# A change to a kernel

A Trainium2 kernel in raw Bass. Each change is traced through the code before it is run; then its result is given, and at the end why.

## The inputs

From the reference program:

~~~python
kernel_name = 'mk_recurrent_d2_jaxref_r8_6437e5'
~~~

The reference program's inputs, by name, type and shape:

~~~text
L0_attn_hidden_states: float32 [4, 1024, 256]
L0_attn_Wq: float32 [256, 256]
L0_attn_bq: float32 [256]
L0_attn_Wk: float32 [128, 256]
L0_attn_bk: float32 [128]
L0_attn_Wv: float32 [128, 256]
L0_attn_bv: float32 [128]
L0_attn_Wo: float32 [256, 256]
L0_attn_bo: float32 [256]
L0_attn_rand_matrix: float32 [8, 16]
L0_ffn_wg: float32 [8, 256]
L0_ffn_w1: float32 [8, 256, 352]
L0_ffn_w2: float32 [8, 176, 256]
L1_attn_Wq: float32 [256, 256]
L1_attn_bq: float32 [256]
L1_attn_Wk: float32 [256, 256]
L1_attn_bk: float32 [256]
L1_attn_Wv: float32 [256, 256]
L1_attn_bv: float32 [256]
L1_attn_Wo: float32 [256, 256]
L1_attn_bo: float32 [256]
L1_ffn_gate_w: float32 [16, 256]
L1_ffn_expert_gate_up: float32 [16, 352, 256]
L1_ffn_expert_down: float32 [16, 256, 176]
L1_ffn_shared_gate_up: float32 [1408, 256]
L1_ffn_shared_down: float32 [256, 704]
L1_ffn_shared_gate_vec: float32 [1, 256]
~~~

## The kernel

This version passes the check below. Parts that the changes do not touch are left out, as marked.

~~~python
from contextlib import ExitStack, contextmanager
import concourse.bass as bass
from concourse import mybir
F32 = mybir.dt.float32
F32R = mybir.dt.float32r
BF16 = mybir.dt.bfloat16
ALU = mybir.AluOpType
ACT = mybir.ActivationFunctionType
AX = mybir.AxisListType
P = 128
BATCH, SEQ, HID = 4, 1024, 256
TOKENS = BATCH * SEQ
TILES = TOKENS // P
KT = HID // P
CHUNK = 512
CHUNKS = TOKENS // CHUNK
TPC = CHUNK // P
HEADS, D = 16, 16
# ... lines 19 to 22 left out
POS_TILES = SEQ // P
# ... lines 24 to 32 left out
MIDS = -(-SHARED // P)
HALF = MID // 2
WU = 2 * MID
WE = KT * WU + 2 * HID
WT = 2 * KT * P + HID
W0 = HID + 2 * KV_HEADS * D + E0
SLOTS0, SLOTS1 = TOKENS * TOP0 // P + E0 - 1, TOKENS * TOP1 // P + E1 - 1
# ... lines 40 to 46 stand in the diff
ROUNDS = GROUPS * BATCH
SPAN = SEQ // CHUNK
@contextmanager
def phase(nc, shared=None):
    if shared is not None:
        yield shared
# ... lines 53 to 57 left out
def new_semaphore(nc, ctx, name):
# ... lines 59 to 63 left out
        self.eng, self.sem, self.n, self.base = eng, sem, 0, 0
# ... lines 65 to 68 left out
def three_passes(pe, out, w_hi, w_lo, x_hi, x_lo, kt, first=True, last=True, check=False):
# ... lines 70 to 84 left out
def standardise(nc, tag, mean_rstd, statistics, load=None, shared=None):
    LOADS = TILES // 4
    with phase(nc, shared) as (ctx, block):
        def sem(name):
            return new_semaphore(nc, ctx, f"{tag}_{name}")
# ... lines 90 to 113 left out
def split_weights(nc, tag, pairs, loads, scale=(), shared=None):
    with phase(nc, shared) as (ctx, block):
        w_in = new_semaphore(nc, ctx, f"{tag}_w_in")
        hi_done = new_semaphore(nc, ctx, f"{tag}_hi_done")
        lo_done = new_semaphore(nc, ctx, f"{tag}_lo_done")
# ... lines 119 to 137 left out
def in_steps(eng, *stages, tiles=TILES, first=None, beside=None):
    most = max(lag for lag, _ in stages)
    first = first or POS_TILES
# ... lines 141 to 161 left out
def first_attention(nc, x_sb, rows, mean_rstd, xs_dram, logits, w_all, bias, cos, sin, rblk, ident, o_dram, shared=None):
    NQ, NQK = HEADS * D, QK_HEADS * D
    NE = E0
    with phase(nc, shared) as (ctx, block):
        def sem(name):
            return new_semaphore(nc, ctx, f"fa_{name}")
        def sb(name, shape, dt=F32):
            return ctx.enter_context(nc.sbuf_tensor(f"fa_{name}", shape, dt))
        def ps(name, shape, n):
            return [ctx.enter_context(nc.psum_tensor(f"fa_{name}{i}", shape, F32)) for i in range(n)]
# ... lines 172 to 186 left out
        psT, psO = ps("psT", [P, CHUNK], 2), ps("psO", [P, CHUNK], 2)
# ... lines 188 to 196 left out
        def _(sp):
            sp.wait_ge(ones_done, 2)
            def keep(t, i, b):
# ... lines 200 to 216 left out
        def _(dve):
            def normalise(t, i, b):
# ... lines 219 to 223 left out
            def low_half(t, i, b):
# ... lines 225 to 288 left out
        def _(act):
            def high_half(t, i, b):
# ... lines 291 to 294 left out
            def keep_logits(t, i, b):
# ... lines 296 to 406 left out
def route(nc, tag, logits, E, TOP, guard, NT, before, every, tile_ids, pos, wts, te, sig=None, shared=None, arena=None, psR=None):
    T = TILES
    with phase(nc, shared) as (ctx, block):
        def sem(name):
            return new_semaphore(nc, ctx, f"{tag}_{name}")
        def sb(name, shape, dt=F32):
            return ctx.enter_context(nc.sbuf_tensor(f"{tag}_{name}", shape, dt))
# ... lines 414 to 417 left out
        else:
            part = [arena[:, k * T * E:(k + 1) * T * E].rearrange("p (t e) -> p t e", e=E) for k in range(3 + TOP)]
# ... lines 420 to 428 left out
        steps, shifted, exp_done, gate_done, cum_done, prefix_done, rank_done, slots_done = (
            sem(x) for x in ("steps", "shifted", "exp_done", "gate_done", "cum_done", "prefix_done", "rank_done", "slots_done"))
# ... lines 431 to 527 left out
def sparse_experts(nc, tag, E, NT, te, w_hi, w_lo, xs_dram, ys_dram, ident, shared=None):
    XR, YR = 4, 4
    with phase(nc, shared) as (ctx, block):
        def sem(name):
            return new_semaphore(nc, ctx, f"{tag}_{name}")
        def sb(name, shape, dt=F32):
            return ctx.enter_context(nc.sbuf_tensor(f"{tag}_{name}", shape, dt))
        def ps(name):
            return [ctx.enter_context(nc.psum_tensor(f"{tag}_{name}{i}", [P, CHUNK], F32)) for i in range(2)]
# ... lines 537 to 540 left out
        psT, psU, psH, psY = ps("psT"), ps("psU"), ps("psH"), ps("psY")
        (xT_done, xhi_done, xlo_done, up_done, silu_done, h_done, hT_done, hhi_done, hlo_done, down_done, y_out) = (
            sem(x) for x in ("xT_done", "xhi_done", "xlo_done", "up_done", "silu_done", "h_done", "hT_done", "hhi_done", "hlo_done",
                             "down_done", "y_out"))
# ... lines 545 to 562 left out
        def _(pe):
            owners = {}
            def load_owner(t, i, b):
                _, values = nc.values_load_multi_w_load_instructions(te[0:1, t:t + 1], (pe.engine,), min_val=0, max_val=E - 1,
# ... lines 567 to 596 left out
            def down(t, i, b):
# ... lines 598 to 602 left out
                for k in range(2):
                    first = KT * WU + k * HID
# ... lines 605 to 655 left out
def project_beside_experts(nc, tag, o_tile, s_dram, wo_dram, bo_dram, w_dram, E, NT, te, w_hi, w_lo, xs_dram, ys_dram, ident):
    XR, YR, RAW, OB, SB = 4, 4, 2, 2, 4
    LAG, PAIR = 2, TILES // E
# ... lines 659 to 661 left out
    with phase(nc) as (ctx, block):
        def sem(name):
            return new_semaphore(nc, ctx, f"{tag}_{name}")
        def sb(name, shape, dt=F32):
            return ctx.enter_context(nc.sbuf_tensor(f"{tag}_{name}", shape, dt))
        def ps(name):
            return [ctx.enter_context(nc.psum_tensor(f"{tag}_{name}{i}", [P, CHUNK], F32)) for i in range(2)]
# ... lines 669 to 675 left out
        psT, psU, psH, psY = ps("psT"), ps("psU"), ps("psH"), ps("psY")
        wo_in, bo_in, oT_done, oT_out, s_done, s_out, hiw_done, low_done = (
# ... lines 678 to 686 left out
        (xT_done, xhi_done, xlo_done, up_done, silu_done, h_done, hT_done, hhi_done, hlo_done, down_done, y_out) = (
            sem(x) for x in ("xT_done", "xhi_done", "xlo_done", "up_done", "silu_done", "h_done", "hT_done", "hhi_done", "hlo_done",
                             "down_done", "y_out"))
# ... lines 690 to 720 left out
        def _(pe):
            owners = {}
            def load_owner(t, i, b):
                _, values = nc.values_load_multi_w_load_instructions(te[0:1, t:t + 1], (pe.engine,), min_val=0, max_val=E - 1,
# ... lines 725 to 773 left out
            def down(t, i, b):
# ... lines 775 to 778 left out
                for k in range(2):
                    first = KT * WU + k * HID
# ... lines 781 to 796 left out
        def _(act):
# ... lines 798 to 812 left out
            def keep(t):
# ... lines 814 to 830 left out
        def _(dve):
# ... lines 832 to 851 left out
            def beside(n):
                for t in projected(n - 1):
                    dve.wait_ge(s_done, t + 1)
# ... lines 855 to 857 left out
                if n < E:
                    dve.wait_ge(hiw_done, n + 1)
                    dve.tensor_tensor(w_lo[:, n, :], raw[:, n % RAW, :], w_hi[:, n, :].bitcast(F32), ALU.subtract).then_inc(low_done, 1)
            dve.wait_ge(bo_in, 16)
            in_steps(dve, (LAG, x_low), (LAG + 1, gated), (LAG + 2, h_low), (LAG + 3, take), tiles=NT, first=FIRST, beside=beside)
def gather(pool, y_dram, pos, dst, tile, TOP, got):
    for k in range(TOP):
        pool.indirect_dma_start(dst[:, k, :], None, y_dram, bass.IndirectOffsetOnAxis(pos[:, tile, k:k + 1], 0)).then_inc(got, 16)
# ... lines 866 to 872 stand in the diff
        def sem(name):
            return new_semaphore(nc, ctx, f"gp_{name}")
        def sb(name, shape, dt=F32):
            return ctx.enter_context(nc.sbuf_tensor(f"gp_{name}", shape, dt))
        def ps(name, shape, n):
# ... lines 878 to 892 stand in the diff
        qk_stored = [sem(f"qk_stored{i}") for i in range(BUFS)]
        def steps(*stages):
            for n in range(TILES + max(lag for lag, _ in stages)):
                for lag, stage in stages:
                    if lag <= n < TILES + lag:
                        stage(n - lag)
        def columns(XT, t, k=slice(None)):
            return XT[:, k, t // TPC % RING, t % TPC * P:t % TPC * P + P]
# ... lines 901 to 908 stand in the diff
                gather(pool, y_dram, pos, y[:, t % R, :, :], t, TOP0, got[t % R])
# ... lines 910 to 916 stand in the diff
                dve.wait_ge(first_done, t + 1)
                a = c[:, t % BUFS, :]
                dve.scalar_tensor_tensor(a, y[:, t % R, 1, :], wts[:, t, 1:2], a, ALU.mult, ALU.add).then_inc(comb_done, 1)
            def residual(t):
                dve.wait_ge(mul_done, t + 1)
                dve.tensor_tensor(x_sb[:, t, :], s_sb[:, t, :], x_sb[:, t, :], ALU.add).then_inc(sum_done, 1)
                dve.wait_ge(sum_done, t + 1)
# ... lines 924 to 928 left out
            def inverse_root(t):
# ... lines 930 to 933 left out
            def normalise(t):
# ... lines 935 to 938 left out
            def low_half(t):
                dve.wait_ge(hi_done, t + 1)
                dve.tensor_tensor(columns(XT_lo, t), psT[t % 2][:].rearrange("p (k n) -> p k n", k=KT),
                                  columns(XT_hi, t).bitcast(F32), ALU.subtract).then_inc(lo_done, 1)
            def values(t):
                dve.wait_ge(v_done, t + 1)
                if t >= BUFS:
                    dve.wait_ge(v_stored[t % BUFS], t // BUFS * 16)
                dve.tensor_tensor(v_st[:, t % BUFS, :, 0:D], psV[t % 2][:, 0:HID].rearrange("p (h d) -> p h d", d=D),
                                  bias_v[:].rearrange("p (h d) -> p h d", d=D), ALU.add).then_inc(v_out, 1)
            def qk_low_half(k):
                m = k % BUFS
                dve.wait_ge(qkhi_out, k + 1)
                if k >= BUFS:
# ... lines 953 to 960 stand in the diff
            def first(t):
                act.wait_ge(got[t % R], 16 * TOP0 * (t // R + 1))
                if t >= BUFS:
                    act.wait_ge(mul_done, t - BUFS + 1)
                act.activation(c[:, t % BUFS, :], y[:, t % R, 0, :], ACT.Copy, scale=wts[:, t, 0:1]).then_inc(first_done, 1)
            def gate(t):
                act.wait_ge(comb_done, t + 1)
                act.activation(c[:, t % BUFS, :], c[:, t % BUFS, :], ACT.Silu).then_inc(gate_done, 1)
            def root(t):
# ... lines 970 to 973 left out
            def keep_logits(t):
                act.wait_ge(v_done, t + 1)
                act.wait_ge(v_out, t + 1)
                act.activation(logits[:, t, :], psV[t % 2][:, HID:NV], ACT.Copy).then_inc(logits_out, 1)
            def high_half(t):
                act.wait_ge(xT_done, t + 1)
# ... lines 980 to 1000 stand in the diff
            def values_and_logits(t):
                pe.wait_ge(lo_done, t + 1)
                if t >= 2:
                    pe.wait_ge(logits_out, t - 1)
                three_passes(pe, psV[t % 2][:, 0:NV], lambda k: columns(XT_hi, t, k), lambda k: columns(XT_lo, t, k),
                             lambda k: w_vr[0][:, k, :], lambda k: w_vr[1][:, k, :], KT).then_inc(v_done, 1)
            def features(k):
                g, m = divmod(k, QK_TILES)
                if m == 0:
                    pe.wait_ge(lo_done, (g + 1) * TPC)
                if k >= BUFS:
                    pe.wait_ge(qklo_out, k - (BUFS - 1))
                three_passes(pe, psK[m][:], lambda j: w_qk[0][:, j, m * P:(m + 1) * P],
                             lambda j: w_qk[1][:, j, m * P:(m + 1) * P], lambda j: XT_hi[:, j, g % RING, :],
                             lambda j: XT_lo[:, j, g % RING, :], KT).then_inc(qk_done, 1)
            steps((BASE, transpose), (BASE + 1, values_and_logits), (BASE + QK_LAG, features))
        @block.sync
        def _(sp):
            def keep(t):
                sp.wait_ge(sum_done, t + 1)
                sp.dma_start(x1_dram[t], x_sb[:, t, :]).then_inc(x1_stored[t % KEPT], 16)
# ... lines 1022 to 1034 stand in the diff
                first = g % SPAN * CHUNK
                sp.wait_ge(qklo_out, k + 1)
# ... lines 1037 to 1047 stand in the diff
def shared_and_gate(nc, tag, w_dram, xt_dram, y_dram, pos, wts, got, sig, x_dram, s_dram, out_dram, shared=None):
    NM = MIDS
    with phase(nc, shared) as (ctx, block):
        def sem(name):
            return new_semaphore(nc, ctx, f"{tag}_{name}")
        def sb(name, shape, dt=F32):
            return ctx.enter_context(nc.sbuf_tensor(f"{tag}_{name}", shape, dt))
# ... lines 1055 to 1060 stand in the diff
        y = sb("y", [P, R, TOP1, HID])
        c = sb("c", [P, TPC, HID])
        xt, stt = sb("xt", [P, 2, TPC, HID]), sb("stt", [P, 2, TPC, HID])
# ... lines 1064 to 1087 stand in the diff
                    sp.wait_ge(stored[g % 2][q], 16 * (g // 2))
                for src, dst in ((x_dram, xt), (s_dram, stt)):
                    sp.dma_start(dst[:, g % 2, q, :], src[t]).then_inc(g_in[g % 2][q], 16)
            def store(t):
                g, q = divmod(t, TPC)
                sp.wait_ge(sum_done, t + 1)
                sp.dma_start(out_dram[t], xt[:, g % 2, q, :]).then_inc(stored[g % 2][q], 16)
            sp.dma_start(raw[:, 0, :], w_dram[0]).then_inc(w_in[0], 16)
            features(0)
            for w in range(1, NM):
                sp.dma_start(raw[:, w, :], w_dram[w]).then_inc(w_in[w], 16)
            features(1)
            for t in range(2 * TPC):
# ... lines 1101 to 1108 stand in the diff
            for i in range(2):
                for q in range(TPC):
                    sp.wait_ge(stored[i][q], 16 * CHUNKS // 2)
        @block.gpsimd
        def _(pool):
            for t in range(TILES):
                if t >= R:
                    pool.wait_ge(part_done, (t - R + 1) * (TOP1 - 1))
                gather(pool, y_dram, pos, y[:, t % R, :, :], t, TOP1, got[t % R])
        @block.scalar
        def _(act):
# ... lines 1120 to 1125 stand in the diff
                if n >= 2:
                    act.wait_ge(lo_done, n - 1)
                act.activation(h[:, b, :], psG[b][:, :], ACT.Silu).then_inc(silu_done, 1)
            def high(g, j):
                n, b = g * NM + j, (g * NM + j) % 2
                act.wait_ge(h_done, n + 1)
                if n >= 2:
                    act.wait_ge(down_done, n - 1)
                act.activation(h_hi[:, b, :], h[:, b, :], ACT.Copy).then_inc(hi_done, 1)
            def first(t):
                act.wait_ge(got[t % R], 16 * TOP1 * (t // R + 1))
                if t >= TPC:
                    act.wait_ge(mul_done, t - TPC + 1)
                act.activation(c[:, t % TPC, :], y[:, t % R, 0, :], ACT.Copy, scale=wts[:, t, 0:1]).then_inc(first_done, 1)
# ... lines 1140 to 1151 stand in the diff
                    if j >= NM - TPC:
                        first(g * TPC + j - (NM - TPC))
            for q in range(TPC):
                gate((CHUNKS - 1) * TPC + q)
        @block.vector
        def _(dve):
# ... lines 1158 to 1163 stand in the diff
                dve.tensor_tensor(h[:, b, :], h[:, b, :], psU[b][:, :], ALU.mult).then_inc(h_done, 1)
            def low(g, j):
                n, b = g * NM + j, (g * NM + j) % 2
                dve.wait_ge(hi_done, n + 1)
                if n >= 2:
                    dve.wait_ge(down_done, n - 1)
                dve.tensor_tensor(h_lo[:, b, :], h[:, b, :], h_hi[:, b, :].bitcast(F32), ALU.subtract).then_inc(lo_done, 1)
            def parts(t):
                dve.wait_ge(first_done, t + 1)
                a = c[:, t % TPC, :]
                for k in range(1, TOP1):
                    dve.scalar_tensor_tensor(a, y[:, t % R, k, :], wts[:, t, k:k + 1], a, ALU.mult, ALU.add).then_inc(part_done, 1)
                    dve.wait_ge(part_done, t * (TOP1 - 1) + k)
            def collect(t):
                dve.wait_ge(y_done, t // TPC + 1)
                a = c[:, t % TPC, :]
                dve.scalar_tensor_tensor(a, psY[t // TPC % 2][:, t % TPC, :], sig[:, t:t + 1], a, ALU.mult, ALU.add)\
                   .then_inc(comb_done, 1)
            def finish(t):
                g, q = divmod(t, TPC)
                dve.wait_ge(gate_done, t + 1)
                dve.wait_ge(g_in[g % 2][q], 32 * (g // 2 + 1))
                s, x = stt[:, g % 2, q, :], xt[:, g % 2, q, :]
# ... lines 1187 to 1198 stand in the diff
                    if g and j < TPC:
                        finish((g - 1) * TPC + j)
                    if j >= NM - TPC:
                        parts(g * TPC + j - (NM - TPC))
            for q in range(TPC):
                collect((CHUNKS - 1) * TPC + q)
            for q in range(TPC):
                finish((CHUNKS - 1) * TPC + q)
        @block.tensor
        def _(pe):
            def up(g, j):
                n, b = g * NM + j, (g * NM + j) % 2
# ... lines 1211 to 1217 stand in the diff
                    col = lambda k: (half * KT + k) * P
                    ins = three_passes(pe, out[:, :], lambda k: w_hi[:, j, col(k):col(k) + P], lambda k: w_lo[:, j, col(k):col(k) + P],
                                       lambda k: X_hi[:, g % 2, k, :], lambda k: X_lo[:, g % 2, k, :], KT)
                ins.then_inc(up_done, 1)
            def down(g, j):
                n, b = g * NM + j, (g * NM + j) % 2
                pe.wait_ge(lo_done, n + 1)
                if j == 0 and g >= 2:
                    pe.wait_ge(comb_done, (g - 1) * TPC)
                for m in range(TPC):
                    ins = three_passes(pe, psY[g % 2][:, m, :], lambda k: h_hi[:, b, m * P:(m + 1) * P],
                                       lambda k: h_lo[:, b, m * P:(m + 1) * P],
                                       lambda k: w_hi[:, j, 2 * KT * P:WT], lambda k: w_lo[:, j, 2 * KT * P:WT], 1,
                                       first=j == 0 and m % 2 == 0, last=j == NM - 1, check=True)
                ins.then_inc(down_done, 1)
                if j == NM - 1:
                    pe.wait_ge(down_done, n + 1)
                    pe.sem_inc(y_done, 1)
            for n in range(N + 1):
                if n < N:
                    up(*divmod(n, NM))
                if n:
                    down(*divmod(n - 1, NM))
def causal_attention(nc, qk_dram, v_dram, ident, mask_qk, ident_b, m_dram, ao_dram, pos, rows, xs_dram, sent, routing):
    SLOTS, PTS, LAG = 3, 3, 2
    with phase(nc) as (ctx, block):
        def sem(name):
            return new_semaphore(nc, ctx, f"ca_{name}")
        def sb(name, shape, dt=F32):
# ... lines 1247 to 1253 stand in the diff
                 for h0 in range(0, GH, min(CHUNK // w, GH))]
        NU = len(units)
        steps = [(c, kt, max(kt * P - c * CHUNK, 0)) for c in range(SPAN) for kt in range((c + 1) * TPC)]
        NS = len(steps)
        cut_steps = [s for s, (c, kt, _) in enumerate(steps) if kt * P >= c * CHUNK]
        WHOLE, FIRST = 7, NU * 7 // 16
        ahead = [list(range(FIRST + (NU - FIRST) * s // WHOLE, FIRST + (NU - FIRST) * (s + 1) // WHOLE)) if s < WHOLE else
                 list(range(FIRST * (s - WHOLE) // (NS - WHOLE), FIRST * (s - WHOLE + 1) // (NS - WHOLE))) for s in range(NS)]
        assert NS * GH % SLOTS == 0 and NS % PTS == 0
        COPY, TURN, USE = (WHOLE - 1, 2), (WHOLE + 2, 3), (WHOLE + 3, 4)
        last_step = [max(s for s, (c, _, _) in enumerate(steps) if c == cc) for cc in range(SPAN)]
        part = sb("part", [P, SPAN, GH, POS_TILES])
        maxima = sb("maxima", [P, GH, POS_TILES])
        NR = GH * POS_TILES
        m_f, m_hi, m_lo = sb("m_f", [NR, P]), sb("m_hi", [NR, P], F32R), sb("m_lo", [NR, P], F32R)
        OT = sb("OT", [P, CHUNK])
        rsum = sb("rsum", [P, TPC, GH])
        waited = sb("waited", [1, PTS + 1])
        o_sb = sb("o_sb", [P, 2, TPC, GH, D])
        BANKS = 3
        psM = [ctx.enter_context(nc.psum_tensor(f"ca_psM{i}", [P, CHUNK], F32)) for i in range(BANKS)]
        psS = [ctx.enter_context(nc.psum_tensor(f"ca_psS{i}", [P, CHUNK], F32)) for i in range(BANKS)]
# ... lines 1276 to 1284 stand in the diff
        LOADS = 5
        masked, slots_done = routing((ctx, block), PT[:, :, :, :].rearrange("p a h n -> p (a h n)"), psX)
        @block.sync
        def _(sp):
            def pull(n):
                slot = n % SLOTS
                if n >= SLOTS:
                    sp.wait_ge(s_done, (n - SLOTS + 1) * (GH * NS))
                rows = qk_dram[:, :, n, :, :].rearrange("c s (r h) n -> s r c (h n)", h=GH)
                for half in range(2):
                    sp.dma_start(QS[half:P:APART, slot, :, :].rearrange("p h n -> p (h n)").bitcast(F32),
                                 rows[0, :, half:half + 1, :].broadcast_to([D, 2, GH * SEQ])).then_inc(stack_in[slot], 16)
                    sp.dma_start(KS[half:P:APART, slot, :, :].rearrange("p h n -> p (h n)").bitcast(F32), rows[1])\
# ... lines 1298 to 1304 stand in the diff
                    sp.dma_start(m_dram[r], m[:, :].bitcast(F32)).then_inc(m_kept, 16)
                sp.wait_ge(m_kept, n * 32 + 32)
                sp.dma_start(QS[STACK:P, slot, :, :].rearrange("r h n -> r (h n)").bitcast(F32),
                             m_dram.rearrange("r m p -> r (m p)")).then_inc(m_in[slot], 16)
            def output(n, c):
                sp.wait_ge(o_out, n * SPAN + c + 1)
                sp.dma_start(ao_dram[n, c * TPC:(c + 1) * TPC, :, :].rearrange("t p c -> p t c"),
                             o_sb[:, c, :, :, :].rearrange("p t h d -> p t (h d)")).then_inc(ao_stored[c], 16)
            for n in range(SLOTS):
                sp.wait_ge(zeros_done, 2 * n + 2)
                if n < SLOTS - 1:
# ... lines 1316 to 1318 left out
                sp.dma_start(KS[STACK:P, n, :, :].rearrange("r h (c n) -> r (h c) n", n=P).bitcast(F32),
                             one_rows[:, :].unsqueeze(1).broadcast_to([2, GH * POS_TILES, P])).then_inc(ones_done, 16)
# ... lines 1321 to 1333 left out
        def _(pool):
# ... lines 1335 to 1340 left out
            def cuts(n):
                for d, s in enumerate(cut_steps):
                    off = steps[s][2]
# ... lines 1344 to 1358 left out
        def _(dve):
# ... lines 1360 to 1385 left out
            def collect(n, c):
                dve.wait_ge(pv_done, n * NS + last_step[c] + 1)
                dve.tensor_copy(OT[:, :], psO[:, :]).then_inc(ot_out, 1)
            def divide(n, c):
                dve.wait_ge(oT_done, n * SPAN + c + 1)
                o4 = psX[:, :].rearrange("p (q h d) -> p q h d", q=TPC, h=GH)
                dve.reciprocal(rsum[:, :, :], o4[:, :, :, D]).then_inc(sum_done, 1)
                dve.wait_ge(sum_done, n * SPAN + c + 1)
                if n:
                    dve.wait_ge(ao_stored[c], n * 16)
                dve.tensor_tensor(o_sb[:, c, :, :, :], o4[:, :, :, 0:D], rsum[:, :, :].unsqueeze(3).broadcast_to([P, TPC, GH, D]),
                                  ALU.mult).then_inc(o_out, 1)
            def step(n, s):
                todo = [(n + 1 + s // WHOLE, u) for u in ahead[s] if n + 1 + s // WHOLE < ROUNDS]
# ... lines 1400 to 1406 left out
                    collect(n, 0)
                if s == USE[0]:
                    divide(n, 0)
                if s == WHOLE + 1 and n + 1 < ROUNDS:
                    negate(n + 1)
                for k in todo[1:]:
# ... lines 1413 to 1418 stand in the diff
            negate(0)
            for u in range(FIRST):
                unit(1, u)
            for n in range(ROUNDS):
                for s in range(NS):
                    step(n, s)
            collect(ROUNDS - 1, 1)
            divide(ROUNDS - 1, 1)
        @block.scalar
        def _(act):
            def exps(n):
                for s, (c, kt, off) in enumerate(steps):
                    if n * NS + s >= PTS:
                        act.wait_ge(pv_done, n * NS + s - (PTS - 1))
                    for h in range(GH):
                        act.wait_ge(s_done, n * (GH * NS) + GH * s + h + 1)
                        act.activation(PT[:, s % PTS, h, off:CHUNK], psS[(GH * s + h) % BANKS][:, off:CHUNK], ACT.Exp)\
                           .then_inc(exp_done, 1)
# ... lines 1437 to 1439 left out
        def _(pe):
# ... lines 1441 to 1454 left out
            def transpose_maxima(n):
                pe.wait_ge(whole_done, n * 2 + 2)
                if n >= 2:
                    pe.wait_ge(o_out, (n - 1) * SPAN)
                pe.transpose(psX[0:NR, 0:P], maxima[:, :, :].rearrange("p h t -> p (h t)"), ident[:, :]).then_inc(mT_done, 1)
            def scores(n, s, h):
                c, kt, off = steps[s]
                tile, slot = GH * s + h, n % SLOTS
                if tile >= BANKS or n:
                    pe.wait_ge(exp_done, n * (GH * NS) + tile - (BANKS - 1))
                pe.matmul(psS[tile % BANKS][:, off:CHUNK], KS[:, slot, h, kt * P:(kt + 1) * P],
                          QS[:, slot, h, c * CHUNK + off:(c + 1) * CHUNK], start=True, stop=True).then_inc(s_done, 1)
            def values(n, s):
                (c, kt, off), slot = steps[s], n % SLOTS
                if s in cut_steps:
                    pe.wait_ge(cut_done, (n * len(cut_steps) + cut_steps.index(s)) * 2 + 2)
                else:
                    pe.wait_ge(exp_done, n * (GH * NS) + GH * s + GH)
# ... lines 1473 to 1479 stand in the diff
            def transpose_out(n, c):
                pe.wait_ge(ot_out, n * SPAN + c + 1)
                if c == 1:
                    pe.wait_ge(o_out, n * SPAN + 1)
                elif n + 1 < ROUNDS:
                    pe.wait_ge(m_neg, n + 2)
                else:
                    pe.wait_ge(o_out, n * SPAN)
                for q in range(TPC):
                    ins = pe.transpose(psX[:, q * P:(q + 1) * P], OT[:, q * P:(q + 1) * P], ident[:, :])
                ins.then_inc(oT_done, 1)
            def step(n, s):
                todo = [(n + 1 + s // WHOLE, u) for u in ahead[s] if n + 1 + s // WHOLE < ROUNDS]
                for h in range(GH):
# ... lines 1494 to 1496 left out
                for k in todo[GH:]:
# ... lines 1498 to 1501 left out
                    transpose_out(n, 0)
                if s == WHOLE and n + 1 < ROUNDS:
                    transpose_maxima(n + 1)
                if n * NS + s >= LAG:
                    values(*divmod(n * NS + s - LAG, NS))
# ... lines 1507 to 1512 stand in the diff
            pe.wait_ge(stack_in[1], 16 * LOADS)
            for u in range(FIRST):
                unit(1, u)
            for n in range(ROUNDS):
                pe.wait_ge(m_in[n % SLOTS], (n // SLOTS + 1) * 16)
                for s in range(NS):
                    if s == WHOLE and n + 2 < ROUNDS:
                        pe.wait_ge(stack_in[(n + 2) % SLOTS], ((n + 2) // SLOTS + 1) * (16 * LOADS))
                    step(n, s)
            for s in range(NS - LAG, NS):
                values(ROUNDS - 1, s)
            transpose_out(ROUNDS - 1, 1)
def project_out(nc, tag, o_tile, keep, s_dram, ident, wo_dram, bo_dram, scale, E, w_dram, w_hi, w_lo, shared=None):
    with phase(nc, shared) as (ctx, block):
        def sem(name):
            return new_semaphore(nc, ctx, f"{tag}_{name}")
        def sb(name, shape):
            return ctx.enter_context(nc.sbuf_tensor(f"{tag}_{name}", shape, F32))
        BUFS, RAW = 4, 2
# ... lines 1532 to 1538 left out
        psT = [ctx.enter_context(nc.psum_tensor(f"{tag}_psT{i}", [P, HID], F32)) for i in range(2)]
        psS = [ctx.enter_context(nc.psum_tensor(f"{tag}_psS{i}", [P, HID], F32)) for i in range(2)]
        oT_done, oT_out, s_done, s_out, hiw_done, low_done = (
            sem(x) for x in ("oT_done", "oT_out", "s_done", "s_out", "hiw_done", "low_done"))
# ... lines 1543 to 1610 left out
        def _(dve):
            def add_bias(t, i, b):
                dve.wait_ge(s_done, t + 1)
# ... lines 1614 to 1617 left out
            def low(t, i, b):
# ... lines 1619 to 1624 left out
                dve.tensor_tensor(w_lo[:, one, :].rearrange("p a n -> p (a n)"), raw[:, r, :],
                                  w_hi[:, one, :].rearrange("p a n -> p (a n)").bitcast(F32), ALU.subtract).then_inc(low_done, 1)
            dve.wait_ge(bo_in, 16)
            in_steps(dve, (1, add_bias), (0, low))
            dve.wait_ge(low_done, E)
def build(nc, a, out):
    x_v = a["x"].rearrange("(t p) n -> t p n", p=P)
    out_v = out.rearrange("b (t p) n -> (b t) p n", p=P)
    def dram(name, shape):
        return nc.dram_tensor(name, shape, F32, kind="Internal").ap()
# ... lines 1635 to 1645 stand in the diff
        def sb(ctx, name, shape, dt=F32):
            return ctx.enter_context(nc.sbuf_tensor(name, shape, dt))
        ident = sb(top, "ident", [P, P])
        pos = [sb(top, f"pos{n}", [P, TILES, k], mybir.dt.uint32) for n, k in enumerate((TOP0, TOP1))]
        wts = [sb(top, f"wts{n}", [P, TILES, k]) for n, k in enumerate((TOP0, TOP1))]
        te = [sb(top, f"te{n}", [1, s], mybir.dt.int32) for n, s in enumerate((SLOTS0, SLOTS1))]
        sig = sb(top, "sig", [P, TILES])
        sent = [[new_semaphore(nc, top, f"sent{n}_{i}") for i in range(8)] for n in range(2)]
        got = [[new_semaphore(nc, top, f"got{n}_{i}") for i in range(4 + 4 * n)] for n in range(2)]
        def row(ap):
            return ap.rearrange("(a n) -> a n", a=1)
        with ExitStack() as held:
            mean_rstd = sb(held, "mean_rstd", [P, TILES, 2])
            logits = sb(held, "logits", [P, TILES, RW1])
            before, every = sb(held, "before", [P, P]), sb(held, "every", [P, P])
# ... lines 1661 to 1736 left out
def kernel(**inputs):
# ... lines 1738 to 1748 left out
    def in_tiles(gate, up, down):
        pad = MIDS * P - SHARED
        gate, up = (np.concatenate([m, np.zeros((HID, pad), m.dtype)], 1) for m in (gate, up))
# ... lines 1752 to 1789 left out
~~~

## The check

Each version is built for the chip and then run in the instruction-level simulator with its race detector on. The run must end, and the outputs must be finite and agree with the reference within bounds. A version can fail by a data race, a semaphore race, a deadlock, NaN or inf, wrong values, a read of memory that it has not written, or a refusal by the build. The simulator fills memory that was never written with NaN and refuses most reads of bytes that still belong to an earlier tile.

## Change 1, to the kernel above

~~~diff
--- before.py
+++ after.py
@@ -40,7 +40,7 @@
 EMPTY = [-(-s // TILES) for s in (SLOTS0, SLOTS1)]
 GH = 4
 GROUPS = HEADS // GH
-STRIP = 32
+STRIP, VW = 32, D + 1
 QK_TILES = 2 * HID // P
 STACK = P - 2
 APART = 4
@@ -866,7 +866,7 @@
 def gate_and_project(nc, y_dram, pos, wts, got, x_sb, s_sb, x1_dram, mean_rstd, logits, w_qk, w_vr, bias_qk, bias_v, ident,
                      qk_dram, v_dram, xt_dram, shared=None):
     BUFS, RING, KEPT = 4, 3, 8
-    R, BASE, QK_LAG = len(got), 10, 5
+    R, BASE, QK_LAG = len(got), 8, 5
     assert BUFS == TPC == QK_TILES and R == BUFS
     NV = HID + RW1
     with phase(nc, shared) as (ctx, block):
@@ -878,15 +878,16 @@
             return [ctx.enter_context(nc.psum_tensor(f"gp_{name}{i}", shape, F32)) for i in range(n)]
         y, c = sb("y", [P, R, TOP0, HID]), sb("c", [P, BUFS, HID])
         XT_hi, XT_lo = sb("XT_hi", [P, KT, RING, CHUNK], F32R), sb("XT_lo", [P, KT, RING, CHUNK], F32R)
-        v_st = sb("v_st", [P, BUFS, HEADS, STRIP])
+        XT = sb("XT", [P, KT, RING, CHUNK])
+        v_st = sb("v_st", [P, BUFS, HEADS, VW])
         qk_hi, qk_lo = sb("qk_hi", [P, BUFS, CHUNK], F32R), sb("qk_lo", [P, BUFS, CHUNK], F32R)
         psT, psV, psK = ps("psT", [P, HID], 2), ps("psV", [P, CHUNK], 2), ps("psK", [P, CHUNK], BUFS)
         count, aggr_step = tile_statistics(nc, ctx, "ln1", x_sb, mean_rstd)
         (first_done, comb_done, gate_done, mul_done, sum_done, eps_done, root_done, rstd_done, xn_done, xT_done, hi_done, lo_done,
-         v_done, v_out, logits_out, pads_done, qk_done, qkhi_out, qklo_out) = (
+         v_done, v_out, logits_out, pads_done, qk_done, qkhi_out, qklo_out, xT_out) = (
             sem(x) for x in ("first_done", "comb_done", "gate_done", "mul_done", "sum_done", "eps_done", "root_done", "rstd_done",
                              "xn_done", "xT_done", "hi_done", "lo_done", "v_done", "v_out", "logits_out", "pads_done", "qk_done",
-                             "qkhi_out", "qklo_out"))
+                             "qkhi_out", "qklo_out", "xT_out"))
         x1_stored = [sem(f"x1_stored{i}") for i in range(KEPT)]
         saved = [sem(f"saved{i}") for i in range(RING)]
         v_stored = [sem(f"v_stored{i}") for i in range(BUFS)]
@@ -901,8 +902,7 @@
         @block.gpsimd
         def _(pool):
             for b in range(BUFS):
-                pool.memset(v_st[:, b, :, D:D + 1], 1.0).then_inc(pads_done, 1)
-                pool.memset(v_st[:, b, :, D + 1:STRIP], 0.0).then_inc(pads_done, 1)
+                pool.memset(v_st[:, b, :, D:VW], 1.0).then_inc(pads_done, 1)
             def rows(t):
                 if t >= R:
                     pool.wait_ge(comb_done, t - R + 1)
@@ -910,7 +910,7 @@
             def product(t):
                 pool.wait_ge(gate_done, t + 1)
                 pool.tensor_tensor(s_sb[:, t, :], s_sb[:, t, :], c[:, t % BUFS, :], ALU.mult).then_inc(mul_done, 1)
-            steps((0, rows), (4, product))
+            steps((0, rows), (2, product))
         @block.vector
         def _(dve):
             def combine(t):
@@ -953,8 +953,8 @@
                     dve.wait_ge(qk_stored[m], k // BUFS * 32)
                 dve.scalar_tensor_tensor(qk_lo[:, m, :], psK[m][:], bias_qk[:, m:m + 1], qk_hi[:, m, :].bitcast(F32),
                                          ALU.add, ALU.subtract).then_inc(qklo_out, 1)
-            dve.wait_ge(pads_done, 2 * BUFS)
-            steps((7, inverse_root), (BASE, normalise), (BASE + 1, low_half), (2, combine), (BASE + 2, values), (5, residual),
+            dve.wait_ge(pads_done, BUFS)
+            steps((5, inverse_root), (BASE, normalise), (BASE + 1, low_half), (1, combine), (BASE + 2, values), (3, residual),
                   (BASE + QK_LAG + 1, qk_low_half))
         @block.scalar
         def _(act):
@@ -980,21 +980,27 @@
                 g = t // TPC
                 if g >= RING and t % TPC == 0:
                     act.wait_ge(qk_done, (g - RING + 1) * QK_TILES)
-                    act.wait_ge(saved[g % RING], 32 * (g // RING))
                 act.activation(columns(XT_hi, t), psT[t % 2][:].rearrange("p (k n) -> p k n", k=KT), ACT.Copy).then_inc(hi_done, 1)
+            def keep_columns(t):
+                g = t // TPC
+                if g >= RING and t % TPC == 0:
+                    act.wait_ge(saved[g % RING], 16 * (g // RING))
+                act.activation(columns(XT, t), psT[t % 2][:].rearrange("p (k n) -> p k n", k=KT), ACT.Copy).then_inc(xT_out, 1)
             def qk_high_half(k):
                 m = k % BUFS
                 act.wait_ge(qk_done, k + 1)
                 if k >= BUFS:
                     act.wait_ge(qk_stored[m], k // BUFS * 32)
                 act.activation(qk_hi[:, m, :], psK[m][:], ACT.Identity, bias=bias_qk[:, m:m + 1]).then_inc(qkhi_out, 1)
-            steps((2, first), (3, gate), (6, root), (BASE + 2, keep_logits), (BASE, high_half), (BASE + QK_LAG, qk_high_half))
+            steps((1, first), (2, gate), (4, root), (BASE, high_half), (BASE, keep_columns), (BASE + 2, keep_logits),
+                  (BASE + QK_LAG, qk_high_half))
         @block.tensor
         def _(pe):
             def transpose(t):
                 pe.wait_ge(xn_done, t + 1)
                 if t >= 2:
                     pe.wait_ge(lo_done, t - 1)
+                    pe.wait_ge(xT_out, t - 1)
                 for k in range(KT):
                     ins = pe.transpose(psT[t % 2][:, k * P:(k + 1) * P], x_sb[:, t, k * P:(k + 1) * P], ident[:])
                 ins.then_inc(xT_done, 1)
@@ -1022,13 +1028,11 @@
             def save(t):
                 g = t // TPC
                 if t % TPC == TPC - 1:
-                    sp.wait_ge(lo_done, t + 1)
-                    for half, XT in enumerate((XT_hi, XT_lo)):
-                        sp.dma_start(xt_dram[half, g], XT[:, :, g % RING, :].bitcast(F32)).then_inc(saved[g % RING], 16)
+                    sp.wait_ge(xT_out, t + 1)
+                    sp.dma_start(xt_dram[g], XT[:, :, g % RING, :]).then_inc(saved[g % RING], 16)
             def store_v(t):
                 sp.wait_ge(v_out, t + 1)
-                sp.dma_start(v_dram.rearrange("(b g) t p c -> b t p g c", g=GROUPS)[t // POS_TILES, t % POS_TILES],
-                             v_st[:, t % BUFS, :, :].rearrange("p (g h) c -> p g (h c)", g=GROUPS)).then_inc(v_stored[t % BUFS], 16)
+                sp.dma_start(v_dram[t], v_st[:, t % BUFS, :, :].rearrange("p h c -> p (h c)")).then_inc(v_stored[t % BUFS], 16)
             def store_qk(k):
                 (g, m), b = divmod(k, QK_TILES), k // POS_TILES
                 side, rows = m // KT, slice(m % KT * P, m % KT * P + P)
@@ -1037,11 +1041,11 @@
                 for half, st in enumerate((qk_hi, qk_lo)):
                     dst = qk_dram[half, side].rearrange("(b g) r n -> b (g r) n", g=GROUPS)[b, rows, first:first + CHUNK]
                     sp.dma_start(dst, st[:, m, :].bitcast(F32)).then_inc(qk_stored[m], 16)
-            steps((5, keep), (BASE + 2, save), (BASE + 2, store_v), (BASE + QK_LAG + 1, store_qk))
+            steps((3, keep), (BASE + 2, save), (BASE + 2, store_v), (BASE + QK_LAG + 1, store_qk))
             for i in range(KEPT):
                 sp.wait_ge(x1_stored[i], 16 * TILES // KEPT)
             for i in range(RING):
-                sp.wait_ge(saved[i], 32 * len(range(i, CHUNKS, RING)))
+                sp.wait_ge(saved[i], 16 * len(range(i, CHUNKS, RING)))
             for b in range(BUFS):
                 sp.wait_ge(v_stored[b], 16 * TILES // BUFS)
                 sp.wait_ge(qk_stored[b], 32 * TILES // BUFS)
@@ -1055,6 +1059,7 @@
         RAW, R = 6, len(got)
         raw = sb("raw", [P, RAW, WT])
         w_hi, w_lo = sb("w_hi", [P, NM, WT], F32R), sb("w_lo", [P, NM, WT], F32R)
+        X = sb("X", [P, 2, KT, CHUNK])
         X_hi, X_lo = sb("X_hi", [P, 2, KT, CHUNK], F32R), sb("X_lo", [P, 2, KT, CHUNK], F32R)
         h = sb("h", [P, 2, CHUNK])
         h_hi, h_lo = sb("h_hi", [P, 2, CHUNK], F32R), sb("h_lo", [P, 2, CHUNK], F32R)
@@ -1064,24 +1069,21 @@
         psG, psU = ([ctx.enter_context(nc.psum_tensor(f"{tag}_{n}{i}", [P, CHUNK], F32)) for i in range(2)] for n in ("psG", "psU"))
         psY = [ctx.enter_context(nc.psum_tensor(f"{tag}_psY{i}", [P, TPC, HID], F32)) for i in range(2)]
         w_in = [sem(f"w_in{i}") for i in range(RAW)]
-        xt_in = [sem(f"xt_in{i}") for i in range(2)]
+        xt_in = [[sem(f"xt_in{i}_{k}") for k in range(KT)] for i in range(2)]
         g_in, stored = ([[sem(f"{n}{i}_{q}") for q in range(TPC)] for i in range(2)] for n in ("g_in", "stored"))
         (hiw_done, low_done, up_done, silu_done, h_done, hi_done, lo_done, down_done, y_done, first_done, part_done, comb_done,
-         gate_done, mul_done, sum_done) = (sem(x) for x in (
+         gate_done, mul_done, sum_done, xhi_done, xlo_done) = (sem(x) for x in (
              "hiw_done", "low_done", "up_done", "silu_done", "h_done", "hi_done", "lo_done", "down_done", "y_done", "first_done",
-             "part_done", "comb_done", "gate_done", "mul_done", "sum_done"))
+             "part_done", "comb_done", "gate_done", "mul_done", "sum_done", "xhi_done", "xlo_done"))
         N = CHUNKS * NM
         AHEAD = [list(range(3))] + [[j + 2] if j + 2 < NM else [] for j in range(1, NM)]
         @block.sync
         def _(sp):
-            def feature(g, part):
-                half, k = divmod(part, KT)
-                if g >= 2 and part == 0:
-                    sp.wait_ge(up_done, (g - 1) * NM)
-                sp.dma_start((X_hi, X_lo)[half][:, g % 2, k, :].bitcast(F32), xt_dram[half, g, :, k]).then_inc(xt_in[g % 2], 16)
             def features(g):
-                for part in range(2 * KT):
-                    feature(g, part)
+                if g >= 2:
+                    sp.wait_ge(xlo_done, (g - 1) * KT)
+                for k in range(KT):
+                    sp.dma_start(X[:, g % 2, k, :], xt_dram[g, :, k]).then_inc(xt_in[g % 2][k], 16)
             def residual(t):
                 g, q = divmod(t, TPC)
                 if g >= 2:
@@ -1101,8 +1103,8 @@
                 residual(t)
             for g in range(CHUNKS):
                 for t in range(g * TPC, (g + 1) * TPC):
-                    if g + 2 < CHUNKS:
-                        feature(g + 2, t % TPC)
+                    if g + 2 < CHUNKS and t % TPC == 0:
+                        features(g + 2)
                     store(t)
                     if t >= 1 and t + 2 * TPC - 1 < TILES:
                         residual(t + 2 * TPC - 1)
@@ -1120,6 +1122,11 @@
             def weights(w):
                 act.wait_ge(w_in[w], 16)
                 act.activation(w_hi[:, w, :], raw[:, w, :], ACT.Copy).then_inc(hiw_done, 1)
+            def features_high(g, k):
+                act.wait_ge(xt_in[g % 2][k], 16 * (g // 2 + 1))
+                if g >= 2 and k == 0:
+                    act.wait_ge(up_done, (g - 1) * NM)
+                act.activation(X_hi[:, g % 2, k, :], X[:, g % 2, k, :], ACT.Copy).then_inc(xhi_done, 1)
             def tile(g, j):
                 n, b = g * NM + j, (g * NM + j) % 2
                 act.wait_ge(up_done, n + 1)
@@ -1140,12 +1147,16 @@
             def gate(t):
                 act.wait_ge(comb_done, t + 1)
                 act.activation(c[:, t % TPC, :], c[:, t % TPC, :], ACT.Silu).then_inc(gate_done, 1)
+            for k in range(KT):
+                features_high(0, k)
             for g in range(CHUNKS):
                 for j in range(NM):
                     if g == 0:
                         for w in AHEAD[j]:
                             weights(w)
                     tile(g, j)
+                    if g + 1 < CHUNKS and j in (1, 2):
+                        features_high(g + 1, j - 1)
                     if g and j < TPC:
                         gate((g - 1) * TPC + j)
                     high(g, j)
@@ -1158,6 +1169,10 @@
             def weights(w):
                 dve.wait_ge(hiw_done, w + 1)
                 dve.tensor_tensor(w_lo[:, w, :], raw[:, w, :], w_hi[:, w, :].bitcast(F32), ALU.subtract).then_inc(low_done, 1)
+            def features_low(g, k):
+                dve.wait_ge(xhi_done, g * KT + k + 1)
+                dve.tensor_tensor(X_lo[:, g % 2, k, :], X[:, g % 2, k, :], X_hi[:, g % 2, k, :].bitcast(F32), ALU.subtract)\
+                   .then_inc(xlo_done, 1)
             def gated(g, j):
                 n, b = g * NM + j, (g * NM + j) % 2
                 dve.wait_ge(silu_done, n + 1)
@@ -1187,12 +1202,16 @@
                 dve.tensor_tensor(s, s, c[:, q, :], ALU.mult).then_inc(mul_done, 1)
                 dve.wait_ge(mul_done, t + 1)
                 dve.tensor_tensor(x, x, s, ALU.add).then_inc(sum_done, 1)
+            for k in range(KT):
+                features_low(0, k)
             for g in range(CHUNKS):
                 for j in range(NM):
                     if g == 0:
                         for w in AHEAD[j]:
                             weights(w)
                     gated(g, j)
+                    if g + 1 < CHUNKS and j in (2, 3):
+                        features_low(g + 1, j - 2)
                     if g and j < TPC:
                         collect((g - 1) * TPC + j)
                     low(g, j)
@@ -1211,7 +1230,7 @@
                 if g == 0:
                     pe.wait_ge(low_done, j + 1)
                 if j == 0:
-                    pe.wait_ge(xt_in[g % 2], 64 * (g // 2 + 1))
+                    pe.wait_ge(xlo_done, (g + 1) * KT)
                 if n >= 2:
                     pe.wait_ge(h_done, n - 1)
                 for half, out in ((0, psG[b]), (1, psU[b])):
@@ -1247,7 +1266,7 @@
             return ctx.enter_context(nc.sbuf_tensor(f"ca_{name}", shape, dt))
         QS, KS = sb("QS", [P, SLOTS, GH, SEQ], F32R), sb("KS", [P, SLOTS, GH, SEQ], F32R)
         one_rows = sb("one_rows", [2, P])
-        VA = sb("VA", [P, SLOTS, POS_TILES, GH * STRIP])
+        VA = sb("VA", [P, SLOTS, POS_TILES, GH * VW])
         PT = sb("PT", [P, PTS, GH, CHUNK])
         units = [(qt, k0, w, h0, min(CHUNK // w, GH)) for qt in range(POS_TILES)
                  for k0, w in [(k, min(CHUNK, (qt + 1) * P - k)) for k in range(0, (qt + 1) * P, CHUNK)]
@@ -1276,9 +1295,9 @@
         psO = ctx.enter_context(nc.psum_tensor("ca_psO", [P, CHUNK], F32))
         psX = ctx.enter_context(nc.psum_tensor("ca_psX", [P, CHUNK], F32))
         (ones_done, zeros_done, filled, unit_done, unit_out, whole_done, mT_done, m_neg, mhi_done, mlo_done, s_done, exp_done, cut_done, pv_done,
-         ot_out, oT_done, sum_done, o_out, m_kept) = (sem(x) for x in (
+         ot_out, oT_done, sum_done, o_out, m_kept, blank_done) = (sem(x) for x in (
              "ones_done", "zeros_done", "filled", "unit_done", "unit_out", "whole_done", "mT_done", "m_neg", "mhi_done", "mlo_done",
-             "s_done", "exp_done", "cut_done", "pv_done", "ot_out", "oT_done", "sum_done", "o_out", "m_kept"))
+             "s_done", "exp_done", "cut_done", "pv_done", "ot_out", "oT_done", "sum_done", "o_out", "m_kept", "blank_done"))
         stack_in = [sem(f"stack_in{i}") for i in range(SLOTS)]
         m_in = [sem(f"m_in{i}") for i in range(SLOTS)]
         ao_stored = [sem("ao_stored0"), sem("ao_stored1")]
@@ -1298,7 +1317,8 @@
                         .then_inc(stack_in[slot], 16)
                 if n >= SLOTS:
                     sp.wait_ge(pv_done, (n - SLOTS + 1) * NS)
-                sp.dma_start(VA[:, slot, :, :], v_dram[n].rearrange("t p c -> p t c")).then_inc(stack_in[slot], 16)
+                values = v_dram.rearrange("(b t) p (g c) -> b g p t c", t=POS_TILES, g=GROUPS)
+                sp.dma_start(VA[:, slot, :, :], values[n // GROUPS, n % GROUPS]).then_inc(stack_in[slot], 16)
             def maxima_rows(n, slot):
                 sp.wait_ge(mlo_done, n + 1)
                 for r, m in enumerate((m_hi, m_lo)):
@@ -1413,6 +1433,7 @@
                     unit(*k)
                 if s == WHOLE - 1 and n + 1 < ROUNDS:
                     whole(n + 1)
+            dve.memset(psO[:, :], 0.0).then_inc(blank_done, 1)
             for u in range(NU):
                 unit(0, u)
             whole(0)
@@ -1473,7 +1494,7 @@
                 if kt == 0 and (n or c):
                     pe.wait_ge(ot_out, n * SPAN + c)
                 for h in range(GH):
-                    ins = pe.matmul(psO[STRIP * h:STRIP * (h + 1), off:CHUNK], VA[:, slot, kt, STRIP * h:STRIP * (h + 1)],
+                    ins = pe.matmul(psO[STRIP * h:STRIP * h + VW, off:CHUNK], VA[:, slot, kt, VW * h:VW * (h + 1)],
                                     PT[:, s % PTS, h, off:CHUNK], start=kt == 0, stop=s == last_step[c],
                                     tile_position=(0, STRIP * h), skip_group_check=True)
                 ins.then_inc(pv_done, 1)
@@ -1507,6 +1528,7 @@
             pe.wait_ge(masked, 2)
             pe.wait_ge(ones_done, 16 * SLOTS)
             pe.wait_ge(stack_in[0], 16 * LOADS)
+            pe.wait_ge(blank_done, 1)
             for u in range(NU):
                 unit(0, u)
             transpose_maxima(0)
@@ -1635,11 +1657,11 @@
     s1_dram = dram("s1_scratch", [TILES, P, HID])
     o_dram = dram("o_scratch", [BATCH, HEADS, SEQ, D])
     qk_dram = dram("qk_scratch", [2, 2, ROUNDS, GH * D, SEQ])
-    v_dram = dram("v_scratch", [ROUNDS, POS_TILES, P, GH * STRIP])
+    v_dram = dram("v_scratch", [TILES, P, HEADS * VW])
     m_dram = dram("m_scratch", [2, GH * POS_TILES, P])
     ao_dram = dram("ao_scratch", [ROUNDS, POS_TILES, P, GH * D])
     x1_dram = dram("x1_scratch", [TILES, P, HID])
-    xt_dram = dram("xt_scratch", [2, CHUNKS, P, KT, CHUNK])
+    xt_dram = dram("xt_scratch", [CHUNKS, P, KT, CHUNK])
     xs_dram = [dram(f"xs{n}_scratch", [EMPTY[n] * TILES * P, HID]) for n in range(2)]
     ys_dram = [dram(f"ys{n}_scratch", [s * P, HID]) for n, s in enumerate((SLOTS0, SLOTS1))]
     with ExitStack() as top:
~~~

### Trace

1. The diff in order.
   - Constants: `VW = D + 1 = 17`; `BASE` 10 to 8.
   - gate_and_project: new SBUF `XT`, `v_st` narrowed to 17 columns, new semaphore `xT_out`, one memset per buffer with `pads_done` counted to `BUFS`. The lags change on Pool, DVE, ACT and SP, and through `BASE` on PE. `high_half` loses its `saved` wait; `keep_columns` is a new ACT read of `psT`; PE gains a wait on `xT_out`; `save` sends one DMA; `v_dram` has a new layout.
   - shared_and_gate: new `X`, `xt_in` per (slot, k), `xhi_done`/`xlo_done`, and `features_high`/`features_low` replacing loaded halves.
   - causal_attention: `VA` narrowed, `psO` memset with `blank_done`, 17-row matmul output.
   - DRAM scratch: `v_dram` and `xt_dram` reshaped.

2. Do the shorter lags deadlock gate_and_project? Take engine step n.
   - DVE `inverse_root(n-5)` needs `root(n-5)`, ACT step n-1. `combine(n-1)` needs `first(n-1)`, ACT step n, which needs `mul_done` for tile n-5, Pool step n-3. `residual(n-3)` needs `product(n-3)`, Pool step n-1.
   - ACT `gate(n-2)` needs `combine(n-2)`, DVE step n-1. `high_half(n-8)` needs PE `transpose(n-8)` in step n. That needs `normalise(n-8)`, which comes before `combine` in DVE step n.
   - `features(4g)` at PE step 4g+13 needs `lo_done` through tile 4g+3, DVE step 4g+12.
   - Every edge goes to an earlier step or an earlier place in the same step, so there is no cycle in the printed stages. The bodies of `inverse_root`, `normalise` and `root` are left out.

3. Can `x1_stored[t % 8]` have two stores in flight? `keep(t+8)` needs `sum_done`, produced in DVE step t+11, later than `normalise(t)` in step t+8. The interval still covers eight tiles; the wait itself stands in a left-out line.

4. The ring `XT`: `keep_columns(12)`, g=3, waits `saved[0] >= 16`; `save` of g=0 is the only earlier increment on that slot. At g=6 the wait is 32. The final waits are 16 times 3, 3 and 2 for 8 chunks. `save` waits `xT_out >= t+1`. Counts agree, and a slot's next DMA follows the wait on its previous one.
   `high_half` without `saved`: no DMA reads `XT_hi` or `XT_lo` now, and their PE readers are covered by `qk_done >= (g-2)*4`. This removal closes.

5. `v_st`: `pool.memset(v_st[:, b, :, D:VW], 1.0)` writes column 16 and increments four times; DVE waits 4, and SP reaches the pads through `v_out`. Store row: 16*17=272, matching `HEADS * VW`. The load splits (g c) with c=68, matching `VA[..., GH * VW]`; n//4 is the batch and n%4 the group, as in `"(b g)"` for `qk_dram`. Shapes agree.

6. `psT` readers. PE writes `psT[t%2]`, and ACT `high_half(t)` reads it and increments `hi_done`. Two instructions then become ready: ACT `keep_columns(t)` reading `psT[t % 2]`, with only an occasional `saved` wait, and DVE `low_half(t)` reading `psT[t % 2]` after `hi_done >= t+1`. Does anything order these two?
   - `low_half(t)` runs in DVE step t+9; `keep_columns(t)` in ACT step t+8, after `root` and `high_half`. Up to `low_half`'s read of `psT`, DVE's only printed wait in that step is its own on `hi_done`; `combine`, with its wait on `first`, comes after it. Neither needs `xT_out` of tile t.
   - `keep_columns` does not wait on `lo_done`. PE's added `pe.wait_ge(xT_out, t - 1)` orders only the next transpose after both readers.
   - For t=0, `hi_done` becomes 1, ACT continues straight into `keep_columns(0)`, and DVE may start `low_half(0)` on the same bank and all four quadrants.
   The Trainium skill's PSUM page states that ScalarE and VectorE accesses to one bank and quadrant at once raise `PSUM_COLLISION`, reads against reads included, and that readers get wrong data. The same phase already separates such readers: `keep_logits` has `act.wait_ge(v_out, t + 1)` before reading the bank that DVE `values` reads. The new pair has no such wait, so this suspicion stays open as an unordered bank access.

7. PSUM reuse by PE: `transpose(t)` waits `lo_done >= t-1` and `xT_out >= t-1`, both covering tile t-2, so write-after-read closes.

8. shared_and_gate counts. `features(2)` waits `xlo_done >= 2`, both low halves of chunk 0. SP issues it at g=0; DVE has done `features_low(0,*)` before its main loop. In general `features(g+2)` needs (g+1)*2 marks, while `features_low(g+1)` is issued in chunk g, so the last slot-g reader is covered earlier still.
   `features_high(g, 0)` waits `up_done >= (g-1)*NM`, so PE has left slot g%2; DVE follows `xhi_done`. PE `up(g,0)` waits `xlo_done >= (g+1)*2`. `features_low(g+1)` at j=2,3 stands after `gated(g,j)`, which depends on no later `up` than (g,3). No cycle appears, and each `xt_in` semaphore has one DMA in flight.

9. `X` is filled by `xt_dram[g, :, k]`, shape [128, 512], before ACT reads it. `X_hi` is written as F32R by Copy and `X_lo` by subtraction: the former values, formed later.

10. Attention: `psO` rows 32h+17 to 32h+31 are no longer written by PE, while `collect` copies all of `psO`. The DVE memset covers them, and PE waits `blank_done >= 1` before anything that could reach `values`. `start=kt == 0` clears bits, not data, as the skill's PSUM page says, so those zeros stay. Output starts 0, 32, 64, 96 match `tile_position`, and column D still holds the row sum. This closes.

11. Space: `XT` adds 12288 bytes per partition against 3840 saved in `v_st`; `X` adds 8192. Totals cannot be formed from the printed lines.

12. Weighing: counts, layouts and pipeline order hold. The riskiest access is the ACT read in `keep_columns` beside DVE `low_half` on one `psT` bank from tile 0, with no ordering line. The remaining doubt is whether the check counts two reads as a bank conflict; the hardware rule does. The forecast is a PSUM bank conflict.

Verdict before the run: it fails with a data race (chance of passing: 36 in 100).

### Result

The version failed with a data race.

~~~text
PsumBankConflict: PSUM bank conflict (core 0): DVE READ(gp_psT0) and the earlier Activation READ(gp_psT0) both use PSUM bank 0, partitions 0-31, and nothing orders them: the earlier instruction is Activation instruction #601 and engine DVE is only synchronized with Activation instructions through #600.
Prior Instruction I-10583 : ACT Activation out=[dt.float32@gp_XT_set:[[3072, 128], [1536, 2], [1, 128]]] in=[dt.float32@gp_psT0_set:[[256, 128], [1, 256]], 0, 1, 0] func=ActivationFunctionType.Copy  update:S[gp_xT_out]++1
Current Instruction I-9974 : DVE TensorTensor wait:S[gp_hi_done]>=1 out=[dt.float32r@gp_XT_lo_set:[[3072, 128], [1536, 2], [1, 128]]] in=[dt.float32@gp_psT0_set:[[256, 128], [1, 256]], dt.float32@gp_XT_hi_set:[[3072, 128], [1536, 2], [1, 128]]] op=AluOpType.subtract  update:S[gp_lo_done]++1
~~~

## Trying a fix

Step 6 found this fault. The prior Activation I-10583, instruction #601, is `keep_columns(0)`; I-9974 is DVE `low_half(0)`, whose `hi_done >= 1` covers Activation only through #600. `low_half` needs `xT_out >= t + 1` before it reads `psT`; SP and PE already wait on that semaphore.

~~~diff
--- before.py
+++ after.py
@@ -939,4 +939,5 @@
             def low_half(t):
                 dve.wait_ge(hi_done, t + 1)
+                dve.wait_ge(xT_out, t + 1)
                 dve.tensor_tensor(columns(XT_lo, t), psT[t % 2][:].rearrange("p (k n) -> p k n", k=KT),
                                   columns(XT_hi, t).bitcast(F32), ALU.subtract).then_inc(lo_done, 1)
~~~

Each DVE read of `psT` now follows both Activation reads, and PE still waits for all readers. `keep_columns(t)` stands in ACT step t+8 and `low_half(t)` in DVE step t+9, so the edge points backward; the `saved` wait concerns a chunk three earlier and closes no cycle. No count or space changes. The remaining risk is a hidden fault in the SBUF totals, the new feature split or the narrowed attention values, whose printed counts and shapes agree. Chance of passing: 87 in 100.

The patched version passed the check.

The pass confirms that `low_half` waiting on `xT_out` closes the conflict without a deadlock; the patched version was not run on a chip. It cures the fault and keeps all of change 1. It gives up any overlap of DVE's `psT` read with the second ACT read of that tile. PE's `xT_out` wait is now implied by its `lo_done` wait, but no run tested removing it. The opposite order, with `keep_columns` waiting on `lo_done`, was not run.

## Why change 1 failed

The deciding rule stands in the Trainium skill's PSUM page: ScalarE and VectorE accesses to one bank and quadrant need ordering, reads included. Before the change `high_half` made ACT's only read of `psT`, so `hi_done` released DVE after it. That page measured read against read on trn2: `PSUM_COLLISION`, status 1004, mostly wrong data. A chip would be harmed whenever the two reads overlap; this kernel was not run on one.

The trace in hindsight. The forecast was right, and step 6 decided it. The result settles step 12's doubt, "whether the check counts two reads as a bank conflict": it does. Step 7's "both covering tile t-2" holds: `lo_done >= t - 1` means tiles 0 to t-2 are finished. Step 2 left the bodies of `inverse_root`, `normalise` and `root` open, and step 3 the left-out wait on `x1_stored`; step 11 formed no space total. The patched version keeps those lags and buffers, so the check accepts them. No second fault showed.

To carry over. When a change adds a second reader of a PSUM bank on one engine, check that each of that engine's reads is ordered against another engine's access to the same bank and quadrant, in either direction, for example: the other engine waits for an increment on the last of the reads or on a later compute instruction of that engine, or the added read waits for the other engine, as `keep_logits` waits on `v_out`. A wait by the next writer does not order the two readers.
